# A change to a kernel

A Trainium2 kernel in raw Bass. Each change is traced through the code before it is run; then its result is given, and at the end why.

## The inputs

From the reference program:

~~~python
kernel_name = 'mk_xattn_ffn_d4_seqx_r8_c1eb67'
~~~

The reference program's inputs, by name, type and shape:

~~~text
x: float32 [4, 256, 256]
ctx_2048: float32 [4, 1601, 256]
pos_BxS2: int32 [4, 1601]
itok_BxS_4096_4607: int32 [4, 256]
L0_xattn_W_qkv: float32 [768, 256]
L0_xattn_W_o: float32 [256, 256]
L0_xattn_beta_q: float32 []
L0_xattn_beta_k: float32 []
L0_xattn_gate: float32 []
L0_xattn_log_tau: float32 []
L0_ffn_W1: float32 [8, 256, 512]
L0_ffn_b1: float32 [8, 512]
L0_ffn_W2: float32 [8, 512, 512]
L0_ffn_b2: float32 [8, 512]
L0_ffn_W3: float32 [8, 512, 256]
L0_ffn_b3: float32 [8, 256]
L0_ffn_Wg: float32 [256, 8]
L0_ffn_bg: float32 [8]
L1_xattn_Wq: float32 [2048, 256]
L1_xattn_Wk: float32 [512, 256]
L1_xattn_Wv: float32 [512, 256]
L1_xattn_Wo: float32 [256, 2048]
L1_xattn_q_norm_w: float32 [128]
L1_xattn_k_norm_w: float32 [128]
L1_ffn_weight: float32 [256, 256]
L1_ffn_scale_weight: float32 [256]
L1_ffn_bias: float32 [256]
L2_xattn_q_w: float32 [256, 256]
L2_xattn_q_b: float32 [256]
L2_xattn_k_w: float32 [256, 256]
L2_xattn_k_b: float32 [256]
L2_xattn_v_w: float32 [256, 256]
L2_xattn_v_b: float32 [256]
L2_xattn_k_img_w: float32 [256, 256]
L2_xattn_k_img_b: float32 [256]
L2_xattn_v_img_w: float32 [256, 256]
L2_xattn_v_img_b: float32 [256]
L2_xattn_o_w: float32 [256, 256]
L2_xattn_o_b: float32 [256]
L2_xattn_norm_q_w: float32 [256]
L2_xattn_norm_k_w: float32 [256]
L2_xattn_norm_k_img_w: float32 [256]
L2_ffn_Wg: float32 [256, 8]
L2_ffn_W1: float32 [8, 256, 352]
L2_ffn_W3: float32 [8, 256, 352]
L2_ffn_W2: float32 [8, 352, 256]
L2_ffn_sw1: float32 [256, 352]
L2_ffn_sw3: float32 [256, 352]
L2_ffn_sw2: float32 [352, 256]
L3_xattn_Wq: float32 [256, 2048]
L3_xattn_Wk: float32 [256, 512]
L3_xattn_Wv: float32 [256, 512]
L3_xattn_Wo: float32 [2048, 256]
L3_xattn_q_norm_w: float32 [128]
L3_xattn_k_norm_w: float32 [128]
L3_ffn_w_gate: float32 [256, 8]
L3_ffn_w_gate_up: float32 [8, 256, 256]
L3_ffn_w_down: float32 [8, 128, 256]
L3_ffn_w_sh_gate_up: float32 [256, 1024]
L3_ffn_w_sh_down: float32 [512, 256]
~~~

## The kernel

This version passes the check below. Parts that the changes do not touch are left out, as marked.

~~~python
from contextlib import ExitStack
import concourse.bass as bass
import numpy as np
from concourse import mybir
from concourse.alu_op_type import AluOpType as ALU
F32 = mybir.dt.float32
F32R = mybir.dt.float32r
I32 = mybir.dt.int32
U32 = mybir.dt.uint32
ACT = mybir.ActivationFunctionType
AX = mybir.AxisListType
P = 128
B, S, D = 4, 256, 256
CTX = 1601
CTXP = CTX + 1
DC = D // P
QT = S // P
TT = B * QT
CTILES = -(-CTX // P)
# ... lines 20 to 22 left out
def flat2(a):
    return a.rearrange("p a b -> p (a b)")
class Step:
    def __init__(self, eng, sem):
        self.eng, self.sem, self.n = eng, sem, 0
    def __call__(self, ins):
        self.n += 1
        ins.then_inc(self.sem, 1)
        self.eng.wait_ge(self.sem, self.n)
class Stage:
    def __init__(self, nc, name):
        self.nc, self.name, self.ctx, self.sems = nc, name, ExitStack(), []
# ... lines 35 to 39 left out
    def sb(self, name, shape, dt=F32):
        return self.ctx.enter_context(self.nc.sbuf_tensor(f"{self.name}_{name}", shape, dt))
    def sem(self, name):
        s = self.ctx.enter_context(self.nc.semaphore(f"{self.name}_{name}"))
        self.sems.append(s)
        return s
    def clear(self):
        nums = sorted(s.num for s in self.sems)
        starts = [n for n in nums if n - 1 not in nums]
        for a in starts:
            e = next(n for n in range(a, a + len(nums) + 1) if n not in nums)
            self.nc.sync.sem_clear(range(a, e))
        self.nc.all_engine_barrier()
def make_constants(nc, m):
    with Stage(nc, "const") as st:
        made = st.sem("made")
        with nc.Block(name="constants") as block:
# ... lines 57 to 66 left out
            def _(act):
                act.wait_ge(made, 4)
                act.activation(m.ident_r[:, :], m.ident[:, :], ACT.Copy).then_inc(made, 1)
                act.activation(m.ones_r[:, :], m.onesf[:, :], ACT.Copy).then_inc(made, 1)
# ... lines 71 to 77 left out
        with nc.Block(name="x_in") as block:
            @block.sync
            def _(sp):
                sp.dma_start(m.x, x_in.rearrange("t (p d) -> p t d", p=P)).then_inc(moved, 16)
                sp.wait_ge(moved, 16)
NORM_SEMS = "loaded extra step var rstd turned hi lo".split()
def norm_block(nc, st, m, x_sb, zt_hi, zt_lo, tiles, x_src, sems, scratch, extra_loads=(), name="norm"):
    loaded, extra, dstep, var_ok, rstd_ok, turned, hi_done, lo_done = sems
# ... lines 86 to 89 left out
    with nc.Block(name=name) as block:
        @block.sync
        def _(sp):
            if x_src is not None:
                sp.dma_start(x_sb[:, :, :], x_src).then_inc(loaded, 16)
            for dst, src in extra_loads:
                sp.dma_start(dst, src).then_inc(extra, 16)
            if extra_loads:
                sp.wait_ge(extra, 16 * len(extra_loads))
# ... lines 99 to 124 left out
        def _(pool):
            pool.wait_ge(var_ok, 1)
            pool.tensor_tensor(rstd[:, 1, :], rstd[:, 0, :], m.nhalf[:, 0:1].to_broadcast([P, tiles]),
                               ALU.pow).then_inc(rstd_ok, 1)
        @block.tensor
        def _(pe):
            for i, (c, t) in enumerate(slots):
                pe.wait_ge(dstep, 2 * tiles + t + 1)
                ins = pe.transpose(m.ps[:, i // per, (i % per) * P:(i % per + 1) * P],
                                   z[:, t, c * P:(c + 1) * P], m.ident[:, :])
                if i % per == per - 1:
                    ins.then_inc(turned, 1)
        @block.scalar
        def _(act):
            for k in range(n_banks):
                act.wait_ge(turned, k + 1)
                act.activation(zt_hi[:, :, :].rearrange("p c n -> p (c n)")[:, k * 512:(k + 1) * 512],
                               m.ps[:, k, :], ACT.Copy).then_inc(hi_done, 1)
def split_weights(nc, st, name, parts, arrived, w_hi, w_lo, more_loads=None, pool_work=None):
    with nc.Block(name=name) as block:
        @block.sync
        def _(sp):
            for (full, _halves, src), got in zip(parts, arrived):
                sp.dma_start(full, src).then_inc(got, 16)
            if more_loads is not None:
                more_loads(sp)
        if pool_work is not None:
            @block.gpsimd
            def _(pool):
                pool_work(pool)
        @block.scalar
        def _(act):
            for (full, halves, _src), got in zip(parts, arrived):
                act.wait_ge(got, 16)
                act.activation(halves[0], full, ACT.Copy).then_inc(w_hi, 1)
        @block.vector
        def _(dve):
            for i, (full, halves, _src) in enumerate(parts):
                dve.wait_ge(w_hi, i + 1)
                dve.tensor_tensor(halves[1], full, halves[0].bitcast(F32), ALU.subtract).then_inc(w_lo, 1)
    st.clear()
def memory_attention(nc, m, w):
# ... lines 167 to 172 left out
    with Stage(nc, "a0") as st:
        x_bs = [st.sb(f"x_b{i}", [P, QT, D]) for i in range(2)]
        zt = [st.sb(f"zt{i}", [P, DC, S], F32R) for i in range(2)]
# ... lines 176 to 179 left out
        wf = st.sb("wf", [P, 2, DC * D])
        wr = [st.sb(f"wr{i}", [P, 2, DC * D], F32R) for i in range(2)]
# ... lines 182 to 191 left out
        w_in = [st.sem("wq_in"), st.sem("wo_in")]
        w_hi, w_lo, knobs_in, kact, dstep, zeroed = [
            st.sem(n) for n in "w_hi w_lo knobs_in kact dstep zeroed".split()]
# ... lines 195 to 202 left out
        GATE, TAU, BQ, BK = range(4)
        with nc.Block(name="a0_knobs") as block:
            @block.sync
            def _(sp):
                for i, n in enumerate(("gate", "log_tau", "beta_q", "beta_k")):
                    sp.dma_start(knob[:, i:i + 1], w[n].partition_broadcast(P)).then_inc(knobs_in, 16)
            @block.scalar
            def _(act):
                act.wait_ge(knobs_in, 64)
                act.activation(knob[:, 4:5], knob[:, GATE:GATE + 1], ACT.Exp, scale=-1.0).then_inc(kact, 1)
                act.activation(knob[:, 5:6], knob[:, TAU:TAU + 1], ACT.Exp).then_inc(kact, 1)
            @block.gpsimd
            def _(pool):
                for i in range(2):
                    pool.memset(ct[i][:, :, CTX:CTXP].bitcast(F32), 0.0).then_inc(zeroed, 1)
# ... lines 218 to 231 left out
        full = (CTILES - 1) * P
# ... lines 233 to 391 left out
                def _(pool):
                    pool.wait_ge(var_ok, 1)
                    pool.tensor_tensor(rstd[:, 1, :], rstd[:, 0, :], m.nhalf[:, 0:1].to_broadcast([P, QT]),
                                       ALU.pow).then_inc(rstd_ok, 1)
# ... lines 396 to 494 left out
HD = 128
KVH, REP = 4, 4
# ... lines 497 to 529 left out
    if kind in ONCE_A_BATCH:
        return g % KVH == ONCE_A_BATCH[kind] and g + KVH < GROUPS
    if kind in ("OX", "Y"):
# ... lines 533 to 547 left out
def grouped_attention(nc, m, name, w, rope):
# ... lines 549 to 564 left out
    with Stage(nc, name) as st:
        x_b = st.sb("x_b", [P, QT, D])
        x_n = st.sb("x_n", [P, QT, D])
        zt = [st.sb(f"zt{i}", [P, DC, S], F32R) for i in range(2)]
# ... lines 569 to 575 left out
        wf = [st.sb(f"wf{k}", [P, n]) for k, n in enumerate((DC * 2 * HD, DC * REP * HD, REP * D))]
        wr = [[st.sb(f"wr{k}{i}", [P, n], F32R) for i in range(2)]
              for k, n in enumerate((DC * 2 * HD, DC * REP * HD, REP * D))]
# ... lines 579 to 613 left out
        with nc.Block(name=f"{name}_once") as block:
# ... lines 615 to 634 left out
        def run(label, turns, attend):
# ... lines 636 to 661 left out
            with nc.Block(name=label) as block:
# ... lines 663 to 987 left out
                def _(dve):
# ... lines 989 to 1035 left out
                    def KR(g, i):
# ... lines 1037 to 1039 left out
                        rows = k_rows[:, t0:t1, :].rearrange("p n (i d) -> p n i d", i=2)
# ... lines 1041 to 1048 left out
                    def QR(g, i):
                        q = i // 2
                        rows = q_rows[:, q, :, :].rearrange("p n (i d) -> p n i d", i=2)
# ... lines 1052 to 1093 left out
                    def NB(g, G):
# ... lines 1095 to 1097 left out
                        dve.tensor_copy(negb[:, G, :], begin(("NB", g, G))).then_inc(item_free, 1)
# ... lines 1099 to 1159 left out
        with nc.Block(name=f"{name}_last") as block:
            @block.sync
            def _(sp):
                sp.wait_ge(x_done, QT)
                sp.dma_start(m.x[:, (B - 1) * QT:B * QT, :], x_b[:, :, :]).then_inc(stored, 16)
                sp.wait_ge(stored, 16)
# ... lines 1166 to 1183 left out
            def _(act):
                for k in range(2):
                    act.wait_ge(item_ready, k + 1)
                    act.activation(ot[0][:, k * 512:(k + 1) * 512], m.ps[:, 2 + k, :], ACT.Copy).then_inc(item_act, 1)
            @block.vector
            def _(dve):
                for k in range(2):
                    dve.wait_ge(item_act, k + 1)
                    dve.tensor_tensor(ot[1][:, k * 512:(k + 1) * 512], m.ps[:, 2 + k, :],
                                      ot[0][:, k * 512:(k + 1) * 512].bitcast(F32), ALU.subtract).then_inc(item_free, 1)
                for q in range(QT):
                    dve.wait_ge(item_ready, 2 + q + 1)
                    dve.tensor_tensor(x_b[:, q, :], x_b[:, q, :], m.ps[:, 4 + q, 0:D], ALU.add).then_inc(x_done, 1)
        st.clear()
# ... lines 1198 to 1203 stand in the diff
        self.z = st.sb("z", [P, TT, D])
        self.zt = [st.sb(f"zt{i}", [P, DC, TOK], F32R) for i in range(2)]
        self.scratch = (st.sb("stats", [P, TT, 6]), st.sb("mv", [P, TT, 2]), st.sb("rstd", [P, 2, TT]), self.z)
        self.nsem = [st.sem("n_" + n) for n in NORM_SEMS]
    def norm(self, nc, st, m, extra=()):
        norm_block(nc, st, m, self.x, self.zt[0], self.zt[1], TT, None, self.nsem, self.scratch, extra,
                   name=f"{st.name}_norm")
        st.clear()
class Gates:
    def __init__(self, st):
        self.wg_f = st.sb("wg_f", [P, DC, NE])
        self.wg = [st.sb(f"wg{i}", [P, DC, NE], F32R) for i in range(2)]
        self.bias = st.sb("gate_bias", [P, NE])
# ... lines 1217 to 1219 left out
        self.top = st.sb("top", [P, TT, 8])
        self.index = st.sb("index", [P, TT, 8], U32)
        self.index_f = st.sb("index_f", [P, TT, 8])
        self.iota_i = st.sb("iota_i", [P, NE], I32)
        self.iota = st.sb("iota", [P, NE])
        self.hot = st.sb("hot", [P, 2, TT, NE])
        self.sems = [st.sem("g_" + n) for n in ("split", "logits", "step", "shifted", "exped", "iota")]
    def route(self, nc, st, m, zt, comb, bias, topk, renorm):
        split, logits, dstep, shifted, exped, iota_ok = self.sems
        with nc.Block(name=f"{st.name}_route") as block:
            @block.scalar
            def _(act):
                act.activation(self.wg[0][:, :, :], self.wg_f[:, :, :], ACT.Copy).then_inc(split, 1)
                act.wait_ge(shifted, 1)
                act.activation(self.prob[:, :, :], self.logit[:, :, :], ACT.Exp).then_inc(exped, 1)
            @block.gpsimd
            def _(pool):
                pool.iota(self.iota_i[:, :], pattern=[[1, NE]], base=0, channel_multiplier=0).then_inc(iota_ok, 1)
# ... lines 1238 to 1249 left out
            def _(dve):
# ... lines 1251 to 1266 left out
                dve.tensor_tensor(self.logit[:, :, :], self.logit[:, :, :], each(self.row[:, 0, :]),
                                  ALU.subtract).then_inc(shifted, 1)
# ... lines 1269 to 1285 left out
                for k in range(topk):
                    step(dve.tensor_tensor(self.hot[:, k, :, :],
                                           self.iota[:, :].unsqueeze(1).to_broadcast([P, TT, NE]),
                                           each(self.index_f[:, :, k]), ALU.is_equal))
                if comb is not None:
                    for k in range(topk):
                        step(dve.tensor_tensor(self.hot[:, k, :, :], self.hot[:, k, :, :],
                                               each(self.top[:, :, k]), ALU.mult))
                    step(dve.tensor_tensor(comb[:, :, 0:NE], self.hot[:, 0, :, :], self.hot[:, 1, :, :], ALU.add))
        st.clear()
# ... lines 1296 to 1338 stand in the diff
                    if t >= 4:
# ... lines 1340 to 1443 stand in the diff
        wf = st.sb("wf", [P, DC, D])
        wr = [st.sb(f"wr{i}", [P, DC, D], F32R) for i in range(2)]
        scale = st.sb("scale", [P, D])
        bias = st.sb("bias", [P, D])
        w_full, w_hi, w_lo, y_ready, y_done, dstep = [
            st.sem(n) for n in ("w_full", "w_hi", "w_lo", "y_ready", "y_done", "dstep")]
        f.norm(nc, st, m, [(flat2(wf[:, :, :]), w["w"]), (scale[:, :], w["scale"].partition_broadcast(P)),
                           (bias[:, :], w["bias"].partition_broadcast(P))])
        with nc.Block(name="f1_linear") as block:
            @block.vector
            def _(dve):
                dve.tensor_tensor(wf[:, :, :], wf[:, :, :], scale[:, :].unsqueeze(1).to_broadcast([P, DC, D]),
                                  ALU.mult).then_inc(w_full, 1)
                dve.wait_ge(w_hi, 1)
                dve.tensor_tensor(wr[1][:, :, :], wf[:, :, :], wr[0][:, :, :].bitcast(F32),
                                  ALU.subtract).then_inc(w_lo, 1)
# ... lines 1460 to 1462 left out
                for t in range(TT):
                    dve.wait_ge(y_ready, t + 1)
                    dve.tensor_tensor(f.x[:, t, :], f.x[:, t, :], m.ps[:, t, 0:D], ALU.add).then_inc(y_done, 1)
            @block.scalar
            def _(act):
                act.wait_ge(w_full, 1)
                act.activation(wr[0][:, :, :], wf[:, :, :], ACT.Copy).then_inc(w_hi, 1)
# ... lines 1470 to 1481 left out
class GatedUnits:
    def __init__(self, st, per):
        self.per = per
        self.wf = st.sb("u_wf", [P, 3, (DC * 2 + 2) * P])
        self.wr = [st.sb(f"u_wr{i}", [P, 3, (DC * 2 + 2) * P], F32R) for i in range(2)]
        self.act = st.sb("u_act", [P, 2, HALF])
        self.full = st.sb("u_full", [P, 2, HALF])
# ... lines 1489 to 1494 left out
    def block(self, nc, m, f, src, weight, name, sizes, ahead):
# ... lines 1496 to 1502 left out
        with nc.Block(name=name) as block:
# ... lines 1504 to 1512 left out
            def _(act):
                def split(u):
                    if u >= 2:
                        act.wait_ge(arrived[u % 3], load_count(u))
                    if u >= 3:
                        act.wait_ge(y_ready, TT * (u - 2))
                    act.activation(self.wr[0][:, u % 3, :], self.wf[:, u % 3, :], ACT.Copy).then_inc(w_hi, 1)
# ... lines 1520 to 1537 left out
            def _(dve):
                if weight is not None:
                    dve.tensor_copy(self.weight[:, :, :], weight).then_inc(weight_ok, 1)
                def split(u):
                    dve.wait_ge(w_hi, u + 1)
                    dve.tensor_tensor(self.wr[1][:, u % 3, :], self.wf[:, u % 3, :],
                                      self.wr[0][:, u % 3, :].bitcast(F32), ALU.subtract).then_inc(w_lo, 1)
                def hidden(u, hf):
# ... lines 1546 to 1553 left out
                    cols = slice(hf * HALF, (hf + 1) * HALF)
# ... lines 1555 to 1584 left out
            def _(pe):
                def gate_up(u, hf):
# ... lines 1587 to 1591 left out
                    for part in range(2):
                        n = 0
                        for c in range(DC):
                            at = c * 2 * P + part * P
# ... lines 1596 to 1618 left out
def silu_experts(nc, m, w):
    SHARED, PER = 4, 6
    BLOCKS = (NE + SHARED) // PER
    with Stage(nc, "f3") as st:
        f = FfnBase(st, m)
        gates = Gates(st)
        comb = st.sb("comb", [P, TT, NE + SHARED])
        units = GatedUnits(st, PER)
        ones_ok = st.sem("ones_ok")
        f.norm(nc, st, m, [(flat2(gates.wg_f[:, :, :]), w["wg"])] + units.first_loads(w["units"]))
        with nc.Block(name="f3_ones") as block:
            @block.gpsimd
            def _(pool):
                pool.memset(comb[:, :, NE:], 1.0).then_inc(ones_ok, 1)
        gates.route(nc, st, m, f.zt, comb, False, 2, True)
        with nc.Fori(0, BLOCKS) as e:
            def weights_of(u):
                first = e * PER if u < PER else ((e + 1) % BLOCKS) * PER
# ... lines 1637 to 1640 left out
def capacity_experts(nc, m, w):
    C = TOK // NE
    H = 352
    SIZES = [min(P, H - a) for a in range(0, H, P)]
    HC = len(SIZES)
    DROPPED = 4.0 * TOK
    EPB = 4
    with Stage(nc, "f2") as st:
        f = FfnBase(st, m)
        gates = Gates(st)
        units = GatedUnits(st, HC)
        upper = st.sb("upper", [P, P])
        upper_r = st.sb("upper_r", [P, P], F32R)
# ... lines 1654 to 1656 left out
        slot = st.sb("slot", [P, NE * C])
        row_i = st.sb("row_i", [P, NE], I32)
        row_f = st.sb("row_f", [P, NE])
        place = st.sb("place", [P, TT, NE])
        flat = st.sb("flat", [P, 3, TT])
        hot = st.sb("hot_slots", [P, 2, NE * C], F32R)
        wf = st.sb("wf", [P, EPB, 2 * DC * H + HC * D])
# ... lines 1664 to 1671 left out
        made, rstep, ranked, flat_ok, hot_ok, disp, xd_ok, fb_ready, fb_ok = [
            st.sem(n) for n in "made rstep ranked flat_ok hot_ok disp xd_ok fb_ready fb_ok".split()]
# ... lines 1674 to 1676 left out
        dt_ok, dt_used, y_done = [st.sem(n) for n in "dt_ok dt_used y_done".split()]
# ... lines 1678 to 1680 left out
        first = gates.hot[:, 0, :, :]
        with nc.Block(name="f2_dispatch") as block:
# ... lines 1683 to 1741 left out
            def _(act):
                act.activation(z_r[0][:, :, :], f.z[:, :, :], ACT.Copy).then_inc(split_z, 1)
                act.wait_ge(disp, TT)
                for c in range(DC):
                    act.activation(xd[:, c, :], flat2(m.ps[:, 1 + 2 * c:3 + 2 * c, :]), ACT.Copy).then_inc(xd_ok, 1)
# ... lines 1747 to 1750 left out
        BLOCKS = NE // EPB
# ... lines 1752 to 1805 left out
                    def output(u):
                        act.wait_ge(oe_ready, u + 1)
                        act.activation(oe_b[0][:, u, :], m.ps[:, 4 + u % 2, 0:D], ACT.Copy).then_inc(oe_hi, 1)
# ... lines 1809 to 1823 left out
                    def output(u):
                        dve.wait_ge(oe_hi, u + 1)
                        dve.tensor_tensor(oe_b[1][:, u, :], m.ps[:, 4 + u % 2, 0:D], oe_b[0][:, u, :].bitcast(F32),
                                          ALU.subtract).then_inc(oe_lo, 1)
# ... lines 1828 to 1838 left out
        with nc.Block(name="f2_combine") as block:
# ... lines 1840 to 1860 left out
def image_text_attention(nc, m, w):
# ... lines 1862 to 1865 left out
    STK = 64
# ... lines 1867 to 1876 left out
    with Stage(nc, "a2") as st:
        zt = [st.sb(f"zt{i}", [P, DC, S], F32R) for i in range(2)]
# ... lines 1879 to 1884 left out
        wr = [[st.sb(f"wr{k}{i}", [P, n], F32R) for i in range(2)] for k, n in enumerate(wide)]
# ... lines 1886 to 1906 left out
        w_in = [st.sem(f"w_in{i}") for i in range(4)]
        w_hi, w_lo, small_in, zeroed, dstep, pstep = [st.sem(n) for n in "w_hi w_lo small_in zeroed dstep pstep".split()]
        (kv_ready, kb_done, sq_done, rstd_ok, kn_done, hi_done, lo_done, turned, ev_a, ev_b) = [
            st.sem(n) for n in "kv_ready kb_done sq_done rstd_ok kn_done hi_done lo_done turned ev_a ev_b".split()]
# ... lines 1911 to 1940 left out
        wf = k_rows[:, :, :].rearrange("p t d -> p (t d)")
        at = [sum(wide[:k]) for k in range(5)]
# ... lines 1943 to 1956 left out
        with nc.Fori(0, B) as b:
# ... lines 1958 to 2151 left out
            with nc.Block(name="a2_attend") as block:
# ... lines 2153 to 2161 left out
                def _(pool):
                    pool.wait_ge(var_ok, 1)
                    pool.tensor_tensor(rstd[:, 1, :], rstd[:, 0, :], m.nhalf[:, 0:1].to_broadcast([P, QT]),
                                       ALU.pow).then_inc(nrstd_ok, 1)
# ... lines 2166 to 2261 left out
                def _(act):
                    def QB(Q):
                        act.wait_ge(qb_turned, Q + 1)
                        for i in range(2):
                            rows = slice(STK * i, STK * (i + 1))
# ... lines 2267 to 2270 left out
                    for n in range(TURNS):
# ... lines 2272 to 2274 left out
                        first = 4 + 2 * (n % 2)
# ... lines 2276 to 2286 left out
                def _(dve):
# ... lines 2288 to 2356 left out
                    for q in range(QT):
                        dve.wait_ge(y_ready, q + 1)
                        dve.tensor_tensor(token_tile(m, b, q), token_tile(m, b, q), m.ps[:, 4 + q, 0:D], ALU.add)\
                           .then_inc(y_done, 1)
# ... lines 2361 to 2373 left out
def by_partition(w):
    w = np.asarray(w)
    *lead, k, n = w.shape
    return np.moveaxis(w.reshape(*lead, k // P, P, n), -2, -3).reshape(*lead, P, -1)
def lay_units(gate, up, down):
    gate, up, down = (np.asarray(a) for a in (gate, up, down))
    n = -(-gate.shape[1] // P)
    out = np.zeros((n, P, 3 * 2 * P), np.float32)
    for u in range(n):
        a, e = u * P, min((u + 1) * P, gate.shape[1])
        for c in range(DC):
            out[u, :, c * 2 * P:c * 2 * P + e - a] = gate[c * P:(c + 1) * P, a:e]
            out[u, :, c * 2 * P + P:c * 2 * P + P + e - a] = up[c * P:(c + 1) * P, a:e]
# ... lines 2387 to 2397 stand in the diff
    out["f2_units"] = lay_units(i["L2_ffn_sw1"], i["L2_ffn_sw3"], i["L2_ffn_sw2"])
    w2 = np.asarray(i["L2_ffn_W2"])
    down = np.zeros((NE, 3 * P, D), np.float32)
    down[:, 0:w2.shape[1]] = w2
    out["f2_experts"] = np.concatenate([by_partition(i["L2_ffn_W1"]), by_partition(i["L2_ffn_W3"]),
                                        by_partition(down)], axis=2)
# ... lines 2404 to 2434 left out
def run_layers(nc, m, d):
    def of(name):
# ... lines 2437 to 2445 left out
def build(nc, dram, out):
    class m:
        pass
    with ExitStack() as ctx:
        m.ident = ctx.enter_context(nc.sbuf_tensor("ident", [P, P], F32))
        m.ident_r = ctx.enter_context(nc.sbuf_tensor("ident_r", [P, P], F32R))
        m.ones_r = ctx.enter_context(nc.sbuf_tensor("ones_r", [P, P], F32R))
        m.onesf = ctx.enter_context(nc.sbuf_tensor("onesf", [P, P], F32))
        m.nhalf = ctx.enter_context(nc.sbuf_tensor("nhalf", [P, 1], F32))
        m.ps = ctx.enter_context(nc.psum_tensor("ps", [P, 8, 512], F32))
        m.x_slots = ctx.enter_context(nc.sbuf_tensor("x_slots", [P, QT + TT, D], F32))
# ... lines 2457 to 2462 stand in the diff
        with Stage(nc, "xout") as st:
            moved = st.sem("moved")
            with nc.Block(name="x_out") as block:
                @block.sync
                def _(sp):
                    sp.dma_start(out.rearrange("b (t p) d -> p (b t) d", p=P), m.x).then_inc(moved, 16)
                    sp.wait_ge(moved, 16)
# ... lines 2470 to 2480 left out
~~~

## The check

Each version is built for the chip and then run in the instruction-level simulator with its race detector on. The run must end, and the outputs must be finite and agree with the reference within bounds. A version can fail by a data race, a semaphore race, a deadlock, NaN or inf, wrong values, a read of memory that it has not written, or a refusal by the build. The simulator fills memory that was never written with NaN and refuses most reads of bytes that still belong to an earlier tile.

## Change 1, to the kernel above

~~~diff
--- before.py
+++ after.py
@@ -1198,6 +1198,9 @@
 NE = 8
 TOK = B * S
 HALF = 512
+SLOT_BLOCK = 256
+SLOT_BLOCKS = 2 * TOK // SLOT_BLOCK + NE - 1
+SLOTS = SLOT_BLOCKS * SLOT_BLOCK
 class FfnBase:
     def __init__(self, st, m):
         self.x = m.x
@@ -1296,43 +1299,183 @@
 def gelu_experts(nc, m, w):
     H = 512
     HC = H // P
+    NB, BS = SLOT_BLOCKS, SLOT_BLOCK
+    BQ = BS // P
+    MOST = TOK // BS
+    U = 2 * HC
+    cuts = [0, DC * H, DC * H + HC * H // 2, DC * H + HC * H, DC * H + HC * H + HC * D]
+    WN = cuts[4] + U
     with Stage(nc, "f0") as st:
         f = FfnBase(st, m)
         gates = Gates(st)
         comb = st.sb("comb", [P, TT, NE])
         comb_t = st.sb("comb_t", [NE, TOK])
         b3 = st.sb("b3", [NE, D])
-        comb_e = st.sb("comb_e", [P, TT])
-        wf = st.sb("wf", [P, 2 * H + HC * H + HC * D])
-        wr = [st.sb(f"wr{i}", [P, 2 * H + HC * H + HC * D], F32R) for i in range(2)]
-        cuts = [0, DC * H, DC * H + HC * H, DC * H + HC * H + HC * D]
-        bias_all = st.sb("bias_all", [P, NE, 2 * HC])
-        bias = st.sb("bias", [P, 2 * HC])
-        full = st.sb("full", [P, 3, HALF])
-        h = [[st.sb(f"h{l}{i}", [P, HC, TOK], F32R) for i in range(2)] for l in range(2)]
-        turned, copied, b3_ready, b3_done = [st.sem(n) for n in ("turned", "copied", "b3_ready", "b3_done")]
-        w_in = [st.sem(f"w_in{i}") for i in range(3)]
-        bias_ok, w_hi, w_lo, comb_ok, h_ready, full_done, hi_done, lo_done, y_ready, y_done = [
-            st.sem(n) for n in ("bias_ok w_hi w_lo comb_ok h_ready full_done hi_done lo_done y_ready y_done").split()]
+        upper = st.sb("upper", [P, P])
+        upper_r = st.sb("upper_r", [P, P], F32R)
+        lane_i, lane = st.sb("lane_i", [P, 1], I32), st.sb("lane", [P, 1])
+        block_i, block_f = st.sb("block_i", [P, NB], I32), st.sb("block_f", [P, NB])
+        hot = st.sb("hot_both", [P, 2, TT, NE])
+        hot_r = st.sb("hot_r", [P, TT, NE], F32R)
+        blocks = st.sb("blocks", [P, 4, 4 + NE])
+        place = st.sb("place", [P, 3, TT, NE])
+        slot_f, slot = st.sb("slot_f", [P, 2, TT]), st.sb("slot", [P, 2, TT], U32)
+        after = st.sb("after", [P, NB, NE])
+        of_f, of = st.sb("of_f", [P, 2, NB]), st.sb("of", [P, NB], U32)
+        wf = st.sb("wf", [P, 3, WN])
+        wr = [st.sb(f"wr{i}", [P, cuts[4]], F32R) for i in range(2)]
+        zb = st.sb("zb", [P, 2, BQ, D])
+        zt = [st.sb(f"zt_b{i}", [P, DC, BS], F32R) for i in range(2)]
+        full = st.sb("full", [P, 3, BS])
+        h = [[st.sb(f"h{l}{i}", [P, HC, BS], F32R) for i in range(2)] for l in range(2)]
+        yb = st.sb("yb", [P, 2, BQ, D])
+        got = st.sb("got", [P, 8, D])
+        made, dstep, const_ok, hot_ok, counted, ranked, of_ok, slot_ok = [
+            st.sem(n) for n in "made dstep const_ok hot_ok counted ranked of_ok slot_ok".split()]
+        turned, copied, b3_ready, b3_done = [st.sem(n) for n in "turned copied b3_ready b3_done".split()]
+        w_in, sent, fetched = m.w_in, m.sent, m.fetched
+        z_in = [st.sem(f"z_in{i}") for i in range(2)]
+        y_out = [st.sem(f"y_out{i}") for i in range(2)]
+        w_hi, w_lo, t_ready, zt_hi, zt_lo, h_ready, hi_done, lo_done, full_done, y_ready, y_done, added = [
+            st.sem(n) for n in ("w_hi w_lo t_ready zt_hi zt_lo h_ready hi_done lo_done full_done y_ready y_done "
+                                "added").split()]
+        with nc.Block(name="f0_fill") as block:
+            @block.gpsimd
+            def _(pool):
+                pool.memset(got[:, 0, :], 0.0).then_inc(made, 1)
+            @block.sync
+            def _(sp):
+                sp.wait_ge(made, 1)
+                sp.dma_start(m.z_slots.rearrange("(p r) d -> p r d", p=P),
+                             got[:, 0:1, :].to_broadcast([P, SLOTS // P, D])).then_inc(m.filled, 16)
         f.norm(nc, st, m, [(flat2(gates.wg_f[:, :, :]), w["wg"]),
-                           (gates.bias[:, :], w["bg"].partition_broadcast(P)), (b3[:, :], w["b3"]),
-                           (bias_all[:, :, :], w["b12"].rearrange("e p n -> p e n"))]
-               + [(wf[:, cuts[i]:cuts[i + 1]], w[f"w{i + 1}"][0, :, :]) for i in range(3)])
+                           (gates.bias[:, :], w["bg"].partition_broadcast(P)), (b3[:, :], w["b3"])])
         gates.route(nc, st, m, f.zt, comb, True, 2, False)
-        def split_high(act, i):
-            act.activation(wr[0][:, cuts[i]:cuts[i + 1]], wf[:, cuts[i]:cuts[i + 1]], ACT.Copy).then_inc(w_hi, 1)
-        def split_low(dve, i, n):
-            dve.wait_ge(w_hi, n)
-            dve.tensor_tensor(wr[1][:, cuts[i]:cuts[i + 1]], wf[:, cuts[i]:cuts[i + 1]],
-                              wr[0][:, cuts[i]:cuts[i + 1]].bitcast(F32), ALU.subtract).then_inc(w_lo, 1)
-        with nc.Block(name="f0_b3") as block:
-            @block.scalar
-            def _(act):
-                split_high(act, 0)
+        fetches = [(k, t) for t in range(TT) for k in range(2)]
+        def split_no(b, part):
+            return 4 * b + part + 1
+        with nc.Block(name="f0_experts") as block:
+            @block.gpsimd
+            def _(pool):
+                def fetch_weights(b):
+                    if b >= 3:
+                        pool.wait_ge(w_lo, split_no(b - 3, 3))
+                        pool.wait_ge(hi_done, U * (b - 2))
+                    pool.indirect_dma_start(out=wf[:, b % 3, :], out_offset=None, in_=w["experts"],
+                                            in_offset=bass.IndirectOffsetOnAxis(ap=of[:, b:b + 1], axis=0))\
+                        .then_inc(w_in[b % 3], 16)
+                pool.memset(upper[:, :], 1.0).then_inc(made, 1)
+                pool.wait_ge(made, 1)
+                pool.affine_select(out=upper[:, :], in_=upper[:, :], compare_op=ALU.is_ge, fill=0.0, base=0,
+                                   pattern=[[1, P]], channel_multiplier=-1).then_inc(made, 1)
+                pool.iota(lane_i[:, :], pattern=[[1, 1]], base=0, channel_multiplier=1).then_inc(made, 1)
+                pool.iota(block_i[:, :], pattern=[[1, NB]], base=0, channel_multiplier=0).then_inc(made, 1)
+                pool.memset(blocks[:, :, :], 0.0).then_inc(made, 1)
+                pool.wait_ge(of_ok, 1)
+                fetch_weights(0)
+                pool.wait_ge(m.filled, 16)
+                pool.wait_ge(slot_ok, 1)
+                for k, t in fetches:
+                    pool.indirect_dma_start(out=m.z_slots, out_offset=bass.IndirectOffsetOnAxis(
+                        ap=slot[:, k, t:t + 1], axis=0), in_=f.z[:, t, :], in_offset=None).then_inc(sent, 16)
+                for b in range(1, NB):
+                    fetch_weights(b)
+                for i in range(2):
+                    pool.wait_ge(y_out[i], 16 * len(range(i, NB, 2)))
+                for j, (k, t) in enumerate(fetches):
+                    if j >= 8:
+                        pool.wait_ge(added, j - 7)
+                    pool.indirect_dma_start(out=got[:, j % 8, :], out_offset=None, in_=m.y_slots,
+                                            in_offset=bass.IndirectOffsetOnAxis(ap=slot[:, k, t:t + 1], axis=0))\
+                        .then_inc(fetched[j % 8], 16)
+            @block.sync
+            def _(sp):
+                def load_rows(b):
+                    if b >= 2:
+                        sp.wait_ge(t_ready, b - 1)
+                    sp.dma_start(zb[:, b % 2, :, :], m.z_slots[b * BS:(b + 1) * BS, :].rearrange("(q p) d -> p q d", p=P))\
+                      .then_inc(z_in[b % 2], 16)
+                sp.wait_ge(sent, 16 * len(fetches))
+                load_rows(0)
+                load_rows(1)
+                for b in range(NB):
+                    if b + 2 < NB:
+                        load_rows(b + 2)
+                    sp.wait_ge(y_done, BQ * (b + 1))
+                    sp.dma_start(m.y_slots[b * BS:(b + 1) * BS, :].rearrange("(q p) d -> p q d", p=P),
+                                 yb[:, b % 2, :, :]).then_inc(y_out[b % 2], 16)
+                for i in range(2):
+                    sp.wait_ge(y_out[i], 16 * len(range(i, NB, 2)))
             @block.tensor
             def _(pe):
+                def rows(b):
+                    pe.wait_ge(z_in[b % 2], 16 * (b // 2 + 1))
+                    if b >= 2:
+                        pe.wait_ge(zt_lo, b - 1)
+                    for c in range(DC):
+                        for q in range(BQ):
+                            at = (c * BQ + q) * P
+                            ins = pe.transpose(m.ps[:, 6 + b % 2, at:at + P], zb[:, b % 2, q, c * P:(c + 1) * P],
+                                               m.ident[:, :])
+                    ins.then_inc(t_ready, 1)
+                def first(b):
+                    pe.wait_ge(w_lo, split_no(b, 0))
+                    pe.wait_ge(zt_lo, b + 1)
+                    for o in range(HC):
+                        u = U * b + o
+                        if u >= 4:
+                            pe.wait_ge(hi_done, u - 3)
+                        n = 0
+                        for c in range(DC):
+                            at = cuts[0] + c * H + o * P
+                            for s, v in ((0, 0), (1, 0), (0, 1)):
+                                ins = pe.matmul(m.ps[:, u % 4, 0:BS], wr[v][:, at:at + P], zt[s][:, c, :],
+                                                start=(n == 0), stop=(n == 3 * DC - 1))
+                                n += 1
+                        ins.then_inc(h_ready, 1)
+                def second(b):
+                    for o in range(HC):
+                        u = U * b + HC + o
+                        pe.wait_ge(hi_done, u - 3)
+                        n = 0
+                        for k in range(HC):
+                            if o == 0:
+                                pe.wait_ge(w_lo, split_no(b, 1 + k // 2))
+                                pe.wait_ge(lo_done, U * b + k + 1)
+                            at = cuts[1] + k * H + o * P
+                            for s, v in ((0, 0), (1, 0), (0, 1)):
+                                ins = pe.matmul(m.ps[:, u % 4, 0:BS], wr[v][:, at:at + P], h[0][s][:, k, :],
+                                                start=(n == 0), stop=(n == 3 * HC - 1))
+                                n += 1
+                        ins.then_inc(h_ready, 1)
+                def third(b):
+                    pe.wait_ge(w_lo, split_no(b, 3))
+                    for q in range(BQ):
+                        if b:
+                            pe.wait_ge(y_done, BQ * (b - 1) + q + 1)
+                        n = 0
+                        for k in range(HC):
+                            if q == 0:
+                                pe.wait_ge(lo_done, U * b + HC + k + 1)
+                            at = cuts[3] + k * D
+                            for s, v in ((0, 0), (0, 1), (1, 0)):
+                                ins = pe.matmul(m.ps[:, 4 + q, 0:D], h[1][s][:, k, q * P:(q + 1) * P],
+                                                wr[v][:, at:at + D], start=(n == 0), stop=(n == 3 * HC - 1))
+                                n += 1
+                        ins.then_inc(y_ready, 1)
+                pe.wait_ge(hot_ok, 1)
                 for t in range(TT):
-                    ins = pe.transpose(m.ps[0:NE, t // 4, (t % 4) * P:(t % 4 + 1) * P], comb[:, t, :], m.ident[:, :])
+                    ins = pe.matmul(m.ps[:, 0, TT * NE:(TT + 1) * NE], m.ones_r[:, :], hot_r[:, t, :],
+                                    start=(t == 0), stop=(t == TT - 1))
+                ins.then_inc(counted, 1)
+                pe.wait_ge(const_ok, 1)
+                for t in range(TT):
+                    for k in range(t + 1):
+                        ins = pe.matmul(m.ps[:, 1, t * NE:(t + 1) * NE], upper_r[:, :] if k == t else m.ones_r[:, :],
+                                        hot_r[:, k, :], start=(k == 0), stop=(k == t))
+                ins.then_inc(ranked, 1)
+                for t in range(TT):
+                    ins = pe.transpose(m.ps[0:NE, 2 + t // 4, (t % 4) * P:(t % 4 + 1) * P], comb[:, t, :], m.ident[:, :])
                 ins.then_inc(turned, 1)
                 pe.wait_ge(copied, 1)
                 for t in range(TT):
@@ -1340,104 +1483,144 @@
                         pe.wait_ge(b3_done, t - 3)
                     pe.matmul(m.ps[:, 4 + t % 4, 0:D], comb_t[:, t * P:(t + 1) * P], b3[:, :],
                               start=True, stop=True).then_inc(b3_ready, 1)
+                pe.wait_ge(b3_done, TT)
+                rows(0)
+                for b in range(NB):
+                    first(b)
+                    if b + 1 < NB:
+                        rows(b + 1)
+                    second(b)
+                    third(b)
+            @block.scalar
+            def _(act):
+                def split(b, part):
+                    act.wait_ge(w_in[b % 3], 16 * (b // 3 + 1))
+                    if b and part == 0:
+                        act.wait_ge(h_ready, U * (b - 1) + HC)
+                    elif b and part < 3:
+                        act.wait_ge(h_ready, U * b)
+                    elif b:
+                        act.wait_ge(y_ready, BQ * b)
+                    act.activation(wr[0][:, cuts[part]:cuts[part + 1]], wf[:, b % 3, cuts[part]:cuts[part + 1]], ACT.Copy)\
+                       .then_inc(w_hi, 1)
+                def rows(b):
+                    act.wait_ge(t_ready, b + 1)
+                    act.activation(flat2(zt[0][:, :, :]), m.ps[:, 6 + b % 2, :], ACT.Copy).then_inc(zt_hi, 1)
+                def unit(b, l, o):
+                    u = U * b + HC * l + o
+                    act.wait_ge(h_ready, u + 1)
+                    if u >= 3:
+                        act.wait_ge(lo_done, u - 2)
+                    bias = wf[:, b % 3, cuts[4] + HC * l + o:cuts[4] + HC * l + o + 1]
+                    act.activation(full[:, u % 3, :], m.ps[:, u % 4, 0:BS], ACT.Gelu, bias=bias).then_inc(full_done, 1)
+                    act.activation(h[l][0][:, o, :], m.ps[:, u % 4, 0:BS], ACT.Gelu, bias=bias).then_inc(hi_done, 1)
+                act.wait_ge(turned, 1)
+                act.activation(comb_t[:, :], flat2(m.ps[0:NE, 2:4, :]), ACT.Copy).then_inc(copied, 1)
+                for part in range(3):
+                    split(0, part)
+                rows(0)
+                for b in range(NB):
+                    for o in range(HC):
+                        unit(b, 0, o)
+                    split(b, 3)
+                    if b + 1 < NB:
+                        rows(b + 1)
+                    unit(b, 1, 0)
+                    if b + 1 < NB:
+                        split(b + 1, 0)
+                    for o in range(1, HC):
+                        unit(b, 1, o)
+                    if b + 1 < NB:
+                        split(b + 1, 1)
+                        split(b + 1, 2)
             @block.vector
             def _(dve):
-                split_low(dve, 0, 1)
-                dve.wait_ge(turned, 1)
-                dve.tensor_copy(comb_t[:, :], flat2(m.ps[0:NE, 0:2, :])).then_inc(copied, 1)
+                step = Step(dve, dstep)
+                def split(b, part):
+                    dve.wait_ge(w_hi, split_no(b, part))
+                    cols = slice(cuts[part], cuts[part + 1])
+                    dve.tensor_tensor(wr[1][:, cols], wf[:, b % 3, cols], wr[0][:, cols].bitcast(F32), ALU.subtract)\
+                       .then_inc(w_lo, 1)
+                def rows(b):
+                    dve.wait_ge(zt_hi, b + 1)
+                    dve.tensor_tensor(flat2(zt[1][:, :, :]), m.ps[:, 6 + b % 2, :],
+                                      flat2(zt[0][:, :, :]).bitcast(F32), ALU.subtract).then_inc(zt_lo, 1)
+                def unit(b, l, o):
+                    u = U * b + HC * l + o
+                    dve.wait_ge(full_done, u + 1)
+                    dve.wait_ge(hi_done, u + 1)
+                    dve.tensor_tensor(h[l][1][:, o, :], full[:, u % 3, :], h[l][0][:, o, :].bitcast(F32),
+                                      ALU.subtract).then_inc(lo_done, 1)
+                def output(b, q):
+                    dve.wait_ge(y_ready, BQ * b + q + 1)
+                    if b >= 2:
+                        dve.wait_ge(y_out[b % 2], 16 * (b // 2))
+                    dve.tensor_copy(yb[:, b % 2, q, :], m.ps[:, 4 + q, 0:D]).then_inc(y_done, 1)
+                def by_expert(a, n):
+                    return a.unsqueeze(1).to_broadcast([P, n, NE])
+                for k in range(2):
+                    step(dve.tensor_tensor(hot[:, k, :, :], by_expert(gates.iota[:, :], TT),
+                                           gates.index_f[:, :, k].unsqueeze(2).to_broadcast([P, TT, NE]), ALU.is_equal))
+                dve.tensor_tensor(hot_r[:, :, :], hot[:, 0, :, :], hot[:, 1, :, :], ALU.add).then_inc(hot_ok, 1)
+                dve.wait_ge(made, 5)
+                dve.tensor_copy(upper_r[:, :], upper[:, :]).then_inc(const_ok, 1)
+                step(dve.tensor_copy(lane[:, :], lane_i[:, :]))
+                step(dve.tensor_copy(block_f[:, :], block_i[:, :]))
+                dve.wait_ge(counted, 1)
+                count = m.ps[:, 0, TT * NE:(TT + 1) * NE]
+                mine, ends, more = (blocks[:, i, 4:4 + NE] for i in range(3))
+                step(dve.tensor_scalar(mine, count, 0.0, None, ALU.is_gt))
+                for i in range(1, MOST):
+                    step(dve.scalar_tensor_tensor(out=mine, in0=count, scalar=float(i * BS), in1=mine,
+                                                  op0=ALU.is_gt, op1=ALU.add))
+                step(dve.tensor_tensor(ends, mine, blocks[:, 0, 3:3 + NE], ALU.add))
+                step(dve.tensor_tensor(more, ends, blocks[:, 1, 2:2 + NE], ALU.add))
+                step(dve.tensor_tensor(ends, more, blocks[:, 2, 0:NE], ALU.add))
+                step(dve.tensor_tensor(after[:, :, :], block_f[:, :].unsqueeze(2).to_broadcast([P, NB, NE]),
+                                       by_expert(ends, NB), ALU.is_ge))
+                step(dve.tensor_reduce(of_f[:, 0, :], after[:, :, :], AX.X, ALU.add))
+                step(dve.tensor_scalar(of_f[:, 0, :], of_f[:, 0, :], float(NE - 1), float(P), ALU.min, ALU.mult))
+                step(dve.tensor_tensor(of_f[:, 1, :], of_f[:, 0, :], lane[:, :].to_broadcast([P, NB]), ALU.add))
+                dve.tensor_copy(of[:, :], of_f[:, 1, :]).then_inc(of_ok, 1)
+                start = blocks[:, 3, 4:4 + NE]
+                step(dve.tensor_tensor(start, ends, mine, ALU.subtract))
+                step(dve.tensor_scalar(start, start, float(BS), -1.0, ALU.mult, ALU.add))
+                dve.wait_ge(ranked, 1)
+                step(dve.tensor_tensor(place[:, 2, :, :], m.ps[:, 1, 0:TT * NE].rearrange("p (t e) -> p t e", e=NE),
+                                       by_expert(start, TT), ALU.add))
+                for k in range(2):
+                    step(dve.tensor_tensor(place[:, k, :, :], place[:, 2, :, :], hot[:, k, :, :], ALU.mult))
+                step(dve.tensor_reduce(slot_f[:, :, :], place[:, 0:2, :, :], AX.X, ALU.add))
+                dve.tensor_copy(slot[:, :, :], slot_f[:, :, :]).then_inc(slot_ok, 1)
                 for t in range(TT):
                     dve.wait_ge(b3_ready, t + 1)
-                    dve.tensor_tensor(f.x[:, t, :], f.x[:, t, :], m.ps[:, 4 + t % 4, 0:D], ALU.add)\
-                       .then_inc(b3_done, 1)
+                    dve.tensor_tensor(f.x[:, t, :], f.x[:, t, :], m.ps[:, 4 + t % 4, 0:D], ALU.add).then_inc(b3_done, 1)
+                for part in range(3):
+                    split(0, part)
+                rows(0)
+                for b in range(NB):
+                    for o in range(HC):
+                        unit(b, 0, o)
+                    split(b, 3)
+                    if b + 1 < NB:
+                        rows(b + 1)
+                    unit(b, 1, 0)
+                    if b + 1 < NB:
+                        split(b + 1, 0)
+                    for o in range(1, HC):
+                        unit(b, 1, o)
+                    if b + 1 < NB:
+                        split(b + 1, 1)
+                        split(b + 1, 2)
+                    for q in range(BQ):
+                        output(b, q)
+                for j, (k, t) in enumerate(fetches):
+                    dve.wait_ge(fetched[j % 8], 16 * (j // 8 + 1))
+                    if k:
+                        dve.wait_ge(added, j)
+                    dve.scalar_tensor_tensor(out=f.x[:, t, :], in0=got[:, j % 8, :], scalar=gates.top[:, t, k:k + 1],
+                                             in1=f.x[:, t, :], op0=ALU.mult, op1=ALU.add).then_inc(added, 1)
         st.clear()
-        units = [(l, hf, o) for l in range(2) for hf in range(2) for o in range(HC)]
-        def done_by(layer, hf):
-            return (layer * 2 + hf + 1) * HC
-        with nc.Fori(0, NE) as e:
-            with nc.Block(name="f0_expert") as block:
-                @block.sync
-                def _(sp):
-                    for i in range(3):
-                        if i:
-                            sp.wait_ge(w_lo, i)
-                        sp.dma_start(wf[:, cuts[i]:cuts[i + 1]], w[f"w{i + 1}"][bass.ds((e + 1) % NE, 1), :, :]
-                                     .rearrange("a p n -> p (a n)")).then_inc(w_in[i], 16)
-                    for i in range(3):
-                        sp.wait_ge(w_in[i], 16)
-                @block.tensor
-                def _(pe):
-                    def wpart(v, l, k, o, n):
-                        at = cuts[l] + k * (D if l == 2 else H) + o
-                        return wr[v][:, at:at + n]
-                    for u, (l, hf, o) in enumerate(units):
-                        if l == 1:
-                            pe.wait_ge(w_hi, 1)
-                            pe.wait_ge(w_lo, 1)
-                        if u >= 6:
-                            pe.wait_ge(lo_done, u - 5)
-                        if l == 1:
-                            pe.wait_ge(lo_done, done_by(0, hf))
-                        src = f.zt if l == 0 else h[0]
-                        K = DC if l == 0 else HC
-                        n = 0
-                        for k in range(K):
-                            for s, v in ((0, 0), (1, 0), (0, 1)):
-                                ins = pe.matmul(m.ps[:, u % 6, :], wpart(v, l, k, o * P, P),
-                                                src[s][:, k, hf * HALF:(hf + 1) * HALF],
-                                                start=(n == 0), stop=(n == 3 * K - 1))
-                                n += 1
-                        ins.then_inc(h_ready, 1)
-                    pe.wait_ge(w_hi, 2)
-                    pe.wait_ge(w_lo, 2)
-                    for t in range(TT):
-                        pe.wait_ge(lo_done, done_by(1, t * P // HALF))
-                        if t >= 2:
-                            pe.wait_ge(y_done, t - 1)
-                        n = 0
-                        for k in range(HC):
-                            for s, v in ((0, 0), (0, 1), (1, 0)):
-                                ins = pe.matmul(m.ps[:, 6 + t % 2, 0:D], h[1][s][:, k, t * P:(t + 1) * P],
-                                                wpart(v, 2, k, 0, D), start=(n == 0), stop=(n == 3 * HC - 1))
-                                n += 1
-                        ins.then_inc(y_ready, 1)
-                @block.scalar
-                def _(act):
-                    split_high(act, 1)
-                    split_high(act, 2)
-                    act.wait_ge(bias_ok, 1)
-                    for u, (l, hf, o) in enumerate(units):
-                        act.wait_ge(h_ready, u + 1)
-                        if u == done_by(0, 1) + 1:
-                            act.wait_ge(w_in[0], 16)
-                            split_high(act, 0)
-                        if u >= 3:
-                            act.wait_ge(lo_done, u - 2)
-                        b = bias[:, l * HC + o:l * HC + o + 1]
-                        act.activation(full[:, u % 3, :], m.ps[:, u % 6, :], ACT.Gelu, bias=b).then_inc(full_done, 1)
-                        act.activation(h[l][0][:, o, hf * HALF:(hf + 1) * HALF], m.ps[:, u % 6, :], ACT.Gelu,
-                                       bias=b).then_inc(hi_done, 1)
-                @block.vector
-                def _(dve):
-                    dve.tensor_copy(comb_e[:, :], comb[:, :, bass.ds(e, 1)].rearrange("p t a -> p (t a)"))\
-                       .then_inc(comb_ok, 1)
-                    dve.tensor_copy(bias[:, :], bias_all[:, bass.ds(e, 1), :].rearrange("p a n -> p (a n)"))\
-                       .then_inc(bias_ok, 1)
-                    split_low(dve, 1, 1)
-                    split_low(dve, 2, 2)
-                    for u, (l, hf, o) in enumerate(units):
-                        if u == done_by(0, 1) + 2:
-                            split_low(dve, 0, 3)
-                        dve.wait_ge(hi_done, u + 1)
-                        cols = slice(hf * HALF, (hf + 1) * HALF)
-                        dve.tensor_tensor(h[l][1][:, o, cols], full[:, u % 3, :],
-                                          h[l][0][:, o, cols].bitcast(F32), ALU.subtract).then_inc(lo_done, 1)
-                    dve.wait_ge(comb_ok, 1)
-                    for t in range(TT):
-                        dve.wait_ge(y_ready, t + 1)
-                        dve.scalar_tensor_tensor(out=f.x[:, t, :], in0=m.ps[:, 6 + t % 2, 0:D],
-                                                 scalar=comb_e[:, t:t + 1], in1=f.x[:, t, :],
-                                                 op0=ALU.mult, op1=ALU.add).then_inc(y_done, 1)
-            st.clear()
 def scaled_linear(nc, m, w):
     with Stage(nc, "f1") as st:
         f = FfnBase(st, m)
@@ -2387,11 +2570,11 @@
         out[u, 0:e - a, 4 * P:] = down[a:e]
     return out
 def lay_ffn(i):
-    out = {"f0_w1": by_partition(i["L0_ffn_W1"]), "f0_w2": by_partition(i["L0_ffn_W2"]),
-           "f0_w3": by_partition(i["L0_ffn_W3"]), "f0_b3": i["L0_ffn_b3"],
+    b12 = np.stack([np.asarray(i["L0_ffn_b1"]), np.asarray(i["L0_ffn_b2"])], axis=1)
+    b12 = b12.reshape(NE, 2, -1, P).transpose(0, 3, 1, 2).reshape(NE, P, -1)
+    experts = [by_partition(i[f"L0_ffn_W{n}"]) for n in (1, 2, 3)] + [b12]
+    out = {"f0_experts": np.concatenate(experts, axis=2).reshape(NE * P, -1), "f0_b3": i["L0_ffn_b3"],
            "f0_wg": by_partition(i["L0_ffn_Wg"]), "f0_bg": i["L0_ffn_bg"]}
-    b12 = np.stack([np.asarray(i["L0_ffn_b1"]), np.asarray(i["L0_ffn_b2"])], axis=1)
-    out["f0_b12"] = b12.reshape(NE, 2, -1, P).transpose(0, 3, 1, 2).reshape(NE, P, -1)
     out |= {"f1_w": by_partition(i["L1_ffn_weight"].T), "f1_scale": i["L1_ffn_scale_weight"],
             "f1_bias": i["L1_ffn_bias"]}
     out["f2_wg"] = by_partition(i["L2_ffn_Wg"])
@@ -2457,6 +2640,11 @@
         m.x = m.x_slots[:, QT:QT + TT, :]
         m.ctx_hi = nc.dram_tensor("ctx_hi", (B, P, DC * CTXP), F32, kind="Internal").ap()
         m.ctx_lo = nc.dram_tensor("ctx_lo", (B, P, DC * CTXP), F32, kind="Internal").ap()
+        m.z_slots = nc.dram_tensor("z_slots", (SLOTS, D), F32, kind="Internal").ap()
+        m.y_slots = nc.dram_tensor("y_slots", (SLOTS, D), F32, kind="Internal").ap()
+        m.filled, m.sent = (ctx.enter_context(nc.semaphore(n)) for n in ("filled", "sent"))
+        m.w_in = [ctx.enter_context(nc.semaphore(f"expert_in{i}")) for i in range(3)]
+        m.fetched = [ctx.enter_context(nc.semaphore(f"fetched{i}")) for i in range(8)]
         make_constants(nc, m)
         copy_x_in(nc, m, dram["x"].rearrange("b (t p) d -> (b t) (p d)", p=P))
         run_layers(nc, m, dram)
~~~

### Trace

1. The hunks in order.
 - Constants: SLOT_BLOCK = 256, SLOT_BLOCKS = 2*1024/256 + 7 = 15, SLOTS = 3840.
 - `gelu_experts` declarations: per-block buffers (`wf` x3, `zb` x2, `yb` x2, `got` x8), routing tables, new stage semaphores.
 - `f0_fill`: zeroes `got[:, 0, :]` and starts a DMA of it over `m.z_slots`.
 - norm loads: the expert weights and `bias_all` are dropped.
 - `f0_experts`: one block over five engines replaces `f0_b3` and the `Fori` over experts. PSUM banks 0-3 hold hidden units, 4-5 outputs, 6-7 transposes; before that 0 counts, 1 ranks, 2-3 comb, 4-7 b3.
 - `lay_ffn`: one table `f0_experts`, [1024, 4104].
 - `build`: two DRAM tensors, and semaphores `filled`, `sent`, `w_in`, `fetched` outside the stage.

2. Layout. cuts = [0, 1024, 2048, 3072, 4096], WN = 4096 + 8 = 4104. `by_partition` gives 1024, 2048 and 1024 columns for W1, W2, W3, and b12 transposed to (NE, P, 2, HC) gives 8. The bias column `cuts[4] + HC * l + o` matches. W2 at `cuts[1] + k * H` spans both middle parts, and part `1 + k // 2` holds k = 0,1 then 2,3. The layout agrees.

3. Space. Three `wf` slots take 49248 bytes, `wr` 32768, `h` 16384, `f.zt` 16384, x 10240, `f.z` 8192, `got` 8192, `zb`, `zt_b` and `yb` 4096 each, `comb_t` 4096, `full` 3072; small tables and constants add under 12 KiB. The total is near 170 KiB against about 208 KiB usable.

4. Fill. `made` reaches 1 and SP issues the DMA. Does the clear in `f.norm` lose its completion? It signals `m.filled`, which is not in `st.sems`. `made` returns to 0, so the later `pool.wait_ge(made, 1)` and `dve.wait_ge(made, 5)` count the five new Pool instructions. `got[:, 0, :]` is next written by a gather, long after `pool.wait_ge(m.filled, 16)`. The fill covers 128*30 = 3840 rows, so padding rows are zero and not NaN.

5. Block table. An expert gets at most 1024 tokens; `mine` is 1 for count > 0, plus 1 each above 256, 512, 768. The prefix sum shifts by 1 (`3:3 + NE`), 2 (`2:2 + NE`), 4 (`0:NE`) into columns zeroed by `pool.memset(blocks...)`, whose completion is in `made` 5. `ends` is inclusive. Block b belongs to the number of `ends` at or below b; a spare block gives 8, cut to 7 by the min. The index is at most 7*128 + 127 = 1023, in range. The worst block sum is 15, since sum of ceil(c/256) with sum 2048 over 8 experts cannot exceed 15.

6. Ranks. `upper` keeps entries where column minus partition >= 0, so the matmul gives an inclusive rank within a tile, and `ones_r` adds earlier tiles. Start is 256*(ends - mine) - 1, so the first slot is 256*(ends - mine). The two picks of a token are different experts, so slots are unique: the Trainium skill's "DMA: Bandwidth & Descriptors" warns that repeated scatter indices in one DMA lose data, and there are none. Eight groups share bank 1, but each closes before the next starts, so a cleared written-bit harms no open sum.

7. DVE same-engine reads. Each table result is wrapped in `step`. The unstepped ones are `hot_r`, `upper_r`, `of`, `slot`; later DVE instructions do not read them. The b3 add writes `f.x[:, t, :]` without a DVE wait, and the final add reads it. Is that ordered? PE does `pe.wait_ge(b3_done, TT)` before `rows(0)`, then `t_ready`, act `zt_hi`, and DVE `dve.wait_ge(zt_hi, 1)`. That chain orders it. For k = 1, `dve.wait_ge(added, j)` orders the two adds to one token tile.

8. Setup banks. Bank 0 (counts) and 1 (ranks) are read by DVE before its b3 adds; banks 2-3 by act before `copied`; 4-7 by the adds. All precede PE's `b3_done` 8. No bank is rewritten early.

9. Hidden units, U = 8. Unit u writes bank u % 4 after `hi_done` u-3, the completion of unit u-4's last PSUM read; DVE reads `full` in SBUF. `full[u % 3]` is rewritten after `lo_done` u-2, which is unit u-3. Units at u = 4 need `hi_done` 1; at b = 14, o = 3 of layer 1, u = 119 needs 116. Right.

10. `h` and `zt`. act's `rows(b+1)` overwrites `zt[0]` after unit (b,0,3), which waited `h_ready` 8b+4, so `first(b)` is finished. `h[0]` at b+1 follows unit (b,1,3), so `second(b)` is finished. `h[1]` at b is written after `split(b, 3)`, which waits `y_ready` 2b, so `third(b-1)` is finished. All close.

11. Weights. Split order on act and DVE is (0,0),(0,1),(0,2),(0,3),(1,0),(1,1),(1,2),(1,3), matching `4 * b + part + 1`. `wr` part 0 waits for 8(b-1)+4, parts 1-2 for 8b, part 3 for `y_ready`. DVE's earlier read of `wr[0]` precedes PE's use through `w_lo`. `wf[b % 3]` is refetched after `w_lo` of (b-3, 3) and `hi_done` 8(b-2); b = 3 needs 4 and 8, so bias reads are over. Only one fetch per `w_in` is in flight.

12. Transposes and rows. `zb[b % 2]` reloads after `t_ready` b-1. Bank 6 + b % 2 is rewritten after `zt_lo` b-1, the later of its two readers, and those readers are serial through `zt_hi`. Columns (c*2+q)*128 match flat `zt`.

13. Outputs. Bank 4+q waits `y_done` 2(b-1)+q+1. `yb` waits `y_out[b % 2]` 16*(b//2): b = 2 needs 16, b = 4 needs 32, b = 14 needs 112. SP issues the store of b-2 after its own `y_done`, so no two stores share a count in flight. The final waits are 128 and 112, eight and seven stores.

14. Deadlock. At b = 1: PE `third(0)` needs `w_lo` 4 and `lo_done` 8. DVE passes `split(1, 1)` and `(1, 2)` before `output(0, *)`; act issues those after `h_ready` 8, given before `third(0)`. Fetch 1 needs no block's compute. `first(1)` needs `w_lo` 5 and `zt_lo` 2, both supplied in block 0. act `split(1, 3)` needs `y_ready` 2, which came before `first(1)`. Fetch 3 needs only block 0. At b = 14 rows and next splits are skipped on all three engines. No cycle.

15. DRAM. Scatters follow `filled`; SP loads follow `sent` 256, the full sum of 16 DMAs, so no partial count is used. Gathers follow both `y_out` totals. Gather j rewrites `got[j % 8]` after `added` j-7, and `fetched` asks 16 then 32. Sixteen scatters into `m.z_slots` are mutually unordered; their rows are disjoint by step 6. If the detector took an indirect write as the whole tensor, it would report a race; no printed line settles that.

16. Values. `gates.top` is the factor that `comb` took from `route`; `renorm` is False. b3 enters through `comb_t`. Each expert output is scaled once per pick. Operands are legal: Pool and DMA touch only SBUF and DRAM, and DVE takes one PSUM input each time.

17. The forecast is a pass. The riskiest new access is the indirect traffic through `m.z_slots`, ordered by `pool.wait_ge(m.filled, 16)` and `sp.wait_ge(sent, 16 * len(fetches))`; the remaining doubt is how the unordered, disjoint scatters are judged.

Verdict before the run: it passes the check (chance of passing: 77 in 100).

### Result

The version passed the check.

## Why change 1 passed

A near version produced NaN or inf:

~~~text
NonfiniteError: z_slots has 17408 nan elements, 26.5625%
~~~

From that version to this one:

~~~diff
--- before.py
+++ after.py
@@ -1331,14 +1331,22 @@
         yb = st.sb("yb", [P, 2, BQ, D])
         got = st.sb("got", [P, 8, D])
-        made, dstep, const_ok, hot_ok, counted, ranked, of_ok, slot_ok, sent = [
-            st.sem(n) for n in "made dstep const_ok hot_ok counted ranked of_ok slot_ok sent".split()]
+        made, dstep, const_ok, hot_ok, counted, ranked, of_ok, slot_ok = [
+            st.sem(n) for n in "made dstep const_ok hot_ok counted ranked of_ok slot_ok".split()]
         turned, copied, b3_ready, b3_done = [st.sem(n) for n in "turned copied b3_ready b3_done".split()]
-        w_in = [st.sem(f"w_in{i}") for i in range(3)]
+        w_in, sent, fetched = m.w_in, m.sent, m.fetched
         z_in = [st.sem(f"z_in{i}") for i in range(2)]
         y_out = [st.sem(f"y_out{i}") for i in range(2)]
-        fetched = [st.sem(f"fetched{i}") for i in range(8)]
         w_hi, w_lo, t_ready, zt_hi, zt_lo, h_ready, hi_done, lo_done, full_done, y_ready, y_done, added = [
             st.sem(n) for n in ("w_hi w_lo t_ready zt_hi zt_lo h_ready hi_done lo_done full_done y_ready y_done "
                                 "added").split()]
+        with nc.Block(name="f0_fill") as block:
+            @block.gpsimd
+            def _(pool):
+                pool.memset(got[:, 0, :], 0.0).then_inc(made, 1)
+            @block.sync
+            def _(sp):
+                sp.wait_ge(made, 1)
+                sp.dma_start(m.z_slots.rearrange("(p r) d -> p r d", p=P),
+                             got[:, 0:1, :].to_broadcast([P, SLOTS // P, D])).then_inc(m.filled, 16)
         f.norm(nc, st, m, [(flat2(gates.wg_f[:, :, :]), w["wg"]),
                            (gates.bias[:, :], w["bg"].partition_broadcast(P)), (b3[:, :], w["b3"])])
@@ -1366,4 +1374,5 @@
                 pool.wait_ge(of_ok, 1)
                 fetch_weights(0)
+                pool.wait_ge(m.filled, 16)
                 pool.wait_ge(slot_ok, 1)
                 for k, t in fetches:
@@ -2634,4 +2643,7 @@
         m.z_slots = nc.dram_tensor("z_slots", (SLOTS, D), F32, kind="Internal").ap()
         m.y_slots = nc.dram_tensor("y_slots", (SLOTS, D), F32, kind="Internal").ap()
+        m.filled, m.sent = (ctx.enter_context(nc.semaphore(n)) for n in ("filled", "sent"))
+        m.w_in = [ctx.enter_context(nc.semaphore(f"expert_in{i}")) for i in range(3)]
+        m.fetched = [ctx.enter_context(nc.semaphore(f"fetched{i}")) for i in range(8)]
         make_constants(nc, m)
         copy_x_in(nc, m, dram["x"].rearrange("b (t p) d -> (b t) (p d)", p=P))
~~~

`load_rows` reads all 256 rows of a block of `m.z_slots`, but the scatters write only the rows that tokens own. Expert counts are rarely multiples of `SLOT_BLOCK`, so padding rows remain, and unused blocks are all padding.

The `f0_fill` block keeps this right. Its DMA from `got[:, 0:1, :]` writes 128*30 = 3840 rows, all of `SLOTS`. `pool.wait_ge(m.filled, 16)` puts the scatters after it, and `sp.wait_ge(sent, 16 * len(fetches))` puts the loads after those. `m.filled` lies outside `st.sems`, so the `st.clear()` in `f.norm` cannot wipe it.

The near version lacks the fill and the wait. Its message gives 17408 NaN elements at 26.5625%, which makes 65536 elements: one block of 256 rows by 256 columns. 17408/256 is 68 rows, so likely one block load met 68 unwritten padding rows. The rule is the checker's: memory never written holds NaN.

By the code, each row has its own column of `zt` and its own row of `yb`, and the gathers fetch only token slots. Finite values in the padding would therefore not reach `f.x` (not run). A NaN or inf there might: the transpose is a matmul with `m.ident`, and nothing shown settles whether it keeps such a value to its own column. The same diff also moves `sent`, `w_in` and `fetched` out of the stage; the message says nothing about that move.

On a chip. No chip run of this version is shown, and a pass in the simulator leaves that open.

The trace in hindsight. The forecast was right. Step 4 decided it: 3840 rows filled, with `m.filled` outside the stage's clear. Step 15 supplied the order from fill to scatter to load.

Step 13 gives a wrong reason: "SP issues the store of b-2 after its own `y_done`, so no two stores share a count". A `y_done` wait does not show that an earlier store landed. What does is `dve.wait_ge(y_out[b % 2], 16 * (b // 2))`: store 2 needs `y_done` 6, which follows `y_out[0]` at 16. Its numbers, 128 and 112, recount correctly.

The pass settles step 15's doubt: the checker accepts 16 mutually unordered scatters to disjoint rows. Step 3's near 170 KiB includes an estimate for small tables, partly on left-out lines.

To carry over. When a change scatters rows into a padded DRAM buffer and loads whole blocks back, check that the padding is written first, that the scatters wait for that fill, and that no stage clear touches the fill's semaphore while its DMA may be in flight.
